# A change to a kernel

A Trainium2 kernel in raw Bass. Each change is traced through the code before it is run; then its result is given, and at the end why.

## The inputs

The reference program's inputs, by name, type and shape:

~~~text
x: float32 [6250, 256]
src: int32 [100000]
dst: int32 [100000]
L0_gnn_W_in: float32 [256, 256]
L0_gnn_b_in: float32 [256]
L0_gnn_W_out: float32 [256, 256]
L0_gnn_b_out: float32 [256]
L0_gnn_W_ih: float32 [768, 512]
L0_gnn_b_ih: float32 [768]
L0_gnn_W_hh: float32 [768, 256]
L0_gnn_b_hh: float32 [768]
L0_ffn_router_w1: float32 [256, 128]
L0_ffn_router_b1: float32 [128]
L0_ffn_router_w2: float32 [128, 6]
L0_ffn_router_b2: float32 [6]
L0_ffn_expert_w1: float32 [6, 256, 256]
L0_ffn_expert_b1: float32 [6, 256]
L0_ffn_expert_w2: float32 [6, 256, 256]
L0_ffn_expert_b2: float32 [6, 256]
L0_ffn_expert_w3: float32 [6, 256, 256]
L0_ffn_expert_b3: float32 [6, 256]
~~~

## The kernel

This version passes the check below. Parts that the changes do not touch are left out, as marked.

~~~python
from contextlib import ExitStack
import concourse.bass as bass
from concourse import mybir
F32 = mybir.dt.float32
F32R = mybir.dt.float32r
F16 = mybir.dt.float16
I32 = mybir.dt.int32
U16 = mybir.dt.uint16
U32 = mybir.dt.uint32
ALU = mybir.AluOpType
ACT = mybir.ActivationFunctionType
AX_X = mybir.AxisListType.X
P = 128
NODES = 6250
EDGES = 100000
D = 256
NB = 50
# ... lines 18 to 22 left out
LO_SCALE = 2048.0
# ... lines 24 to 27 left out
OH = 8
BATCHES = NS // BATCH
VISITS = BATCHES - 1 + NB
# ... lines 31 to 63 left out
ROW = D + 8
# ... lines 65 to 67 left out
STREAMS = 4
# ... lines 69 to 74 left out
def gnn_moe_program(nc, x, edges, w, out, table, lists, means, routed):
    ctx = ExitStack()
    with ctx:
        def sb(name, shape, dt):
            return ctx.enter_context(nc.sbuf_tensor(name, shape, dt))
# ... lines 80 to 86 left out
        zeros16 = sb("zeros16", [P, 512], F16)
# ... lines 88 to 159 left out
        late_at = region_at + 4 * late
        ln_h = [over(late_at + 4 * k * LB * D, [LB, D]) for k in range(2)]
        ln_split = [over(late_at + 4 * (2 + k) * LB * D, [LB, 2 * D], F16) for k in range(2)]
        assert late + 4 * LB * D <= at["live"]
        gather_row = [gather_row_0, sb("gather_row_1", [P, NS], I32)]
        receiver = [receiver_0, sb("receiver_1", [P, NS], F32)]
        neg_mean, square_sum, rstd, rstd_plus, rstd_big, mean_scaled, mean_big, root_a, root_b = [
            sb(n, [P, NB + 1], F32) for n in ("neg_mean", "square_sum", "rstd", "rstd_plus", "rstd_big", "mean_scaled",
                                              "mean_big", "root_a", "root_b")]
        spread_base = sb("spread_base", [P, NB], F16)
        ring_at = -(-nc.sbuf_base // 32) * 32
        ring = sb("ring", [P, RING, 2 * D], F16)
# ... lines 172 to 178 stand in the diff
        w_gate, gate_lo = twin_sb("w_gate", [P, 6, G3])
        gate_bias = sb("gate_bias", [4, G3 + D], F32)
        ring_words = ring[:].rearrange("p a b -> p (a b)").bitcast(F32)
        w_ih_raw = ring_words[:, 0:4 * G3].rearrange("p (a b) -> p a b", a=4)
        w_conv = ring_words[:, 4 * G3:4 * G3 + 4 * D].rearrange("p (a b) -> p a b", a=4)
        b_conv = sb("b_conv", [P, 8], F32)
        r_b1 = sb("r_b1", [P, 1], F32)
        r_w2 = sb("r_w2", [P, NE], F32)
        r_b2 = sb("r_b2", [P, 2, NE], F32)
        e_b1 = sb("e_b1", [P, NE, 2], F32)
        e_b2 = sb("e_b2", [P, NE, 2], F32)
        r_w1 = carve("dense", [2, P])
# ... lines 191 to 200 left out
        mean_a_t = carve("dense", [2, D])
# ... lines 202 to 222 left out
        rows = over(gate_hi_at, [2, STREAMS, 2, ROW])
# ... lines 224 to 241 left out
        logits = sb("logits", [P, 2, NE], F32)
        prob = sb("prob", [P, 2, 8], F32)
        top = sb("top", [P, 2, 8], F32)
        top_at = sb("top_at", [P, 2, 8], U32)
        rt = sb("rt", [P, 24], F32)
        coef_two = sb("coef_two", [P, 2, 2, NE], F32)
        place = sb("place", [P, 2, 2, NE], F32)
        place_two = sb("place_two", [P, 2, 2], F32)
        place_sum = sb("place_sum", [P, 2], F32)
        place_i = sb("place_i", [P, 3, 4], I32)
        place_at = sb("place_at", [P, 2, 4], F32)
        names = ("consts const_step spread_ready edges_in ln_mean ln_stats rows_scaled h_ready hi_ready split_ready table_stored "
# ... lines 254 to 260 stand in the diff
                 "new_ready xn_ready xn_turned xn_T_ready router_summed router_ready "
                 "logits_summed shifted_ready exp_ready prob_gap_ready gap_exp_ready coef_ready "
                 "gate_step norm_step ffn_step place_step route_consts places_summed places_read list_marked list_used "
                 "xn_landed out_landed trash_ready iters_ready feat_turned feat_ready l1_summed h1_ready "
                 "l2_summed h2_ready l3_summed biased w1_ready w2_ready result_ready result_free added list_copied list_picked").split()
        ln_in = [sem(f"ln_in{i}") for i in range(2)]
        spill_landed = [sem(f"spill_landed{i}") for i in range(2)]
        x_landed = [sem(f"x_landed{i}") for i in range(2)]
        S = {n: sem(n) for n in names}
        scatter_landed = sem("scatter_landed")
        ring_landed = [[sem(f"ring_landed{d}_{i}") for i in range(ring_slots[d] // BATCH)] for d in range(2)]
        store_landed = [sem(f"store_landed{i}") for i in range(2)]
        rows_in = [[sem(f"rows_in{i}_{k}") for k in range(STREAMS)] for i in range(2)]
        N_CONSTS = 21
        sums, counts = (banks[4], banks[6]), (banks[5], banks[7])
# ... lines 276 to 288 left out
        def _(pool):
# ... lines 290 to 302 left out
            g.memset(zeros16[:], 0.0).then_inc(c, 1)
# ... lines 304 to 380 left out
            def gather_tokens(i):
                par, k = i // STREAMS % 2, i % STREAMS
                for h in range(2):
                    g.indirect_dma_start(
                        out=rows[:, par, k, h, :], out_offset=None, in_=routed[:],
# ... lines 386 to 405 left out
        def _(sp):
# ... lines 407 to 413 left out
            for q in range(4):
                sp.dma_start(entries[:, q * (NS // 4):(q + 1) * (NS // 4)],
                             zeros16[:, 0:NS // 2].bitcast(I32)).then_inc(S["list_zeroed"], 16)
            for q in range(2):
                sp.dma_start(means[NP + q * P:NP + q * P + P, :], zeros16[:].bitcast(F32)
                             ).then_inc(S["list_zeroed"], 16)
                sp.dma_start(out[NP + q * P:NP + q * P + P, :], zeros16[:].bitcast(F32)
                             ).then_inc(S["list_zeroed"], 16)
                sp.dma_start(routed[NP + q * P:NP + q * P + P, 0:D], zeros16[:].bitcast(F32)
                             ).then_inc(S["list_zeroed"], 16)
                sp.dma_start(routed[NP + q * P:NP + q * P + P, D:ROW], zeros16[:, 0:2 * (ROW - D)].bitcast(F32)
# ... lines 425 to 459 left out
        def _(act):
# ... lines 461 to 483 left out
            def ln_sums(s_):
                k = s_ % 2
                act.wait_ge(ln_in[k], (s_ // 2 + 1) * 16)
                for t_ in range(LB):
                    col = s_ * LB + t_
                    ins = a.activation(ln_h[k][:, t_, :], ln_x[k][:, t_, :], ACT.Identity, scale=-1.0 / D,
# ... lines 490 to 497 left out
            def ln_rows(s_):
# ... lines 499 to 502 left out
                for t_ in range(LB):
                    col = s_ * LB + t_
                    ins = a.activation(ln_h[k][:, t_, :], ln_x[k][:, t_, :], ACT.Identity,
                                       scale=rstd_big[:, col:col + 1], bias=mean_big[:, col:col + 1])
                ins.then_inc(S["h_ready"], 1)
                act.wait_ge(S["h_ready"], s_ + 1)
                a.copy(ln_split[k][:, :, 0:D], ln_h[k]).then_inc(S["hi_ready"], 1)
            for s_ in range(LN_GROUPS):
                ln_sums(s_)
            act.wait_ge(S["fold_summed"], 1)
            a.copy(gate_bias[0:2, 0:2 * D], banks[0][0:2, 0:2 * D])
            a.copy(gate_bias[0:2, 2 * D:G3], banks[1][0:2, 0:D]).then_inc(S["bias_folded"], 1)
            act.wait_ge(S["fold_summed"], 2)
            for m in range(4):
                a.copy(w_gate[:, m, 0:2 * D], banks[2 + m][:, 0:2 * D])
                ins = a.copy(w_gate[:, m, 2 * D:G3], banks[6 + m // 2][:, m % 2 * D:m % 2 * D + D])
            ins.then_inc(S["fold_done"], 1)
# ... lines 520 to 529 stand in the diff
            def slot_steps(d, t, out_):
                a.activation(out_, iota_half, ACT.Sign, scale=-1.0, bias=slot_of[d][:, bass.ds(t, 1)]
                             ).then_inc(S["column_ready"], 1)
            act.wait_ge(S["half_ready"], 1)
            act.wait_ge(S["merged"], 2 * NB + 4)
            with act.Fori(0, SORT_GROUPS // SETS) as r:
                for g_ in range(SETS):
                    act.wait_ge(S["sort_used"], r * SETS + (g_ + 1))
                    act.sem_inc(S["turn"], 1)
# ... lines 539 to 546 stand in the diff
            def visit_step(j, b, past):
                at_ = b + j
                act.wait_ge(S["node_onehot_used"], at_ + (OH + 1 - SETS))
# ... lines 550 to 579 stand in the diff
            act.sem_inc(S["xn_landed"], 16)
            act.sem_inc(S["out_landed"], 16)
            out_pairs = out.rearrange("(q t p) d -> q p t d", t=2, p=P)
            routed_pairs = routed.rearrange("(q t p) d -> q p t d", t=2, p=P)
            def load_tile(r, o):
                jj, t_ = o % 2, r * 2 + o
                if not (isinstance(r, int) and o < 2):
                    act.wait_ge(S["tile_a_turned"], t_ - 1)
                    act.wait_ge(S["h_tile_ready"], t_ - 1)
                    act.sem_inc(S["turn"], 1)
                for tile, src_ in ((x_t, x_tiles), (mean_a_t, means_tiles)):
                    act.dma_start(tile[:, jj, :], src_[bass.ds(t_, 1), :, :].rearrange("a p d -> (a p) d")
                                  ).then_inc(x_landed[jj], 16)
            def node_rows(r, o):
                jj, t_ = o % 2, r * 2 + o
                act.wait_ge(x_landed[jj], r * 32 + (o // 2 * 32 + 32))
                act.sem_inc(S["turn"], 1)
                act.wait_ge(S["x_used"], t_ + 1)
                act.sem_inc(S["turn"], 1)
                a.activation(h_t[:, jj, :], x_t[:, jj, :], ACT.Identity, scale=rstd[:, bass.ds(t_, 1)],
                             bias=mean_scaled[:, bass.ds(t_, 1)])
                a.activation(xh_t[:, jj, :], x_t[:, jj, :], ACT.Identity, scale=rstd_plus[:, bass.ds(t_, 1)],
                             bias=mean_scaled[:, bass.ds(t_, 1)]).then_inc(S["h_tile_ready"], 1)
            def tile_a(r, o):
# ... lines 604 to 610 stand in the diff
            def new_values(r, o):
                act.wait_ge(S["pre_new_ready"], r * 2 + (o + 1))
                a.activation(new_t, gate_tmp, ACT.Tanh).then_inc(S["new_ready"], 1)
            def turned_pair(q):
                act.wait_ge(S["xn_turned"], q + 1)
                a.copy(xn_T.rearrange("p c (t m) -> p t c m", t=2),
                       turned[:].rearrange("p (t c m) -> p t c m", t=2, c=2)).then_inc(S["xn_T_ready"], 1)
            def routing(q):
                act.wait_ge(S["router_summed"], q + 1)
                a.activation(router_h, route_bank[:, 0:2 * P], ACT.Relu, bias=r_b1[:, 0:1]
                             ).then_inc(S["router_ready"], 1)
            def scores(q):
# ... lines 623 to 678 left out
                act.sem_inc(S["turn"], 1)
# ... lines 680 to 682 left out
            def hidden(i, k, e_, summed, bias, ready):
                act.wait_ge(summed, i + 1)
                act.sem_inc(S["turn"], 1)
# ... lines 686 to 689 left out
            def scale_result(i, par, k, e_):
                act.wait_ge(S["biased"], i + (STREAMS + 1))
                act.sem_inc(S["turn"], 1)
                for h in range(2):
                    ins = a.activation(result[:, k, h, :], result[:, k, h, :], ACT.Copy,
                                       scale=rows[:, par, k, h, bass.ds(e_ + D, 1)])
                ins.then_inc(S["result_ready"], 1)
            def expert_body(r, par, more):
                first = r * (2 * STREAMS) + par * STREAMS
                act.sem_inc(S["turn"], 1)
# ... lines 700 to 705 left out
                for k in range(STREAMS):
                    if more:
# ... lines 708 to 717 left out
        def _(v):
# ... lines 719 to 726 left out
            def inverse_root(chain, y, variance, v_, t_, parts=1):
                chain(e.tensor_scalar(v_, variance, 1.0 / parts, EPS, ALU.mult, ALU.add))
                chain(e.tensor_single_scalar(t_.bitcast(I32), v_.bitcast(I32), 1, ALU.arith_shift_right))
                chain(e.tensor_scalar(y.bitcast(I32), t_.bitcast(I32), -1.0, float(ROOT_SEED), ALU.mult, ALU.add))
                for _ in range(ROOT_STEPS):
                    chain(e.tensor_tensor(t_, y, y, ALU.mult))
                    chain(e.scalar_tensor_tensor(out=t_, in0=t_, scalar=-0.5, in1=v_, op0=ALU.mult, op1=ALU.mult))
                    chain(e.scalar_tensor_tensor(out=y, in0=t_, scalar=1.5, in1=y, op0=ALU.add, op1=ALU.mult))
            def row_scales():
# ... lines 736 to 738 left out
                e.tensor_scalar(rstd_big[:], rstd[:], LO_SCALE, None, ALU.mult)
                step(e.tensor_tensor(mean_scaled[:], neg_mean[:], rstd[:], ALU.mult))
                e.tensor_scalar(mean_big[:], mean_scaled[:], LO_SCALE, None, ALU.mult).then_inc(S["rows_scaled"], 1)
# ... lines 742 to 746 left out
            def positions(d):
# ... lines 748 to 754 left out
                step(e.scalar_tensor_tensor(out=s2, in0=v_, scalar=256.0, in1=s1, op0=ALU.mult, op1=ALU.add))
                step(e.scalar_tensor_tensor(out=payload[:, d, :], in0=s2, scalar=1.0, in1=valid,
                                            op0=ALU.add, op1=ALU.mult))
# ... lines 758 to 764 left out
                step(e.tensor_scalar(position, iota_cols[:, 0:NS], float(P), pad_position[:, 0:1], ALU.mult, ALU.add))
# ... lines 766 to 775 left out
                for h in range(2):
                    cols = slice(h * HS, h * HS + HS)
                    step(e.tensor_tensor_scan(prefix[:, cols], ones_wide, banks[h][:, 0:HS],
                                              prefix[:, HS - 1:HS] if h else 0.0, ALU.mult, ALU.add))
# ... lines 780 to 785 left out
                step(e.scalar_tensor_tensor(out=first_row[0:1, 0:NB], in0=base_row[0:1, 0:NB], scalar=float(P),
                                            in1=base_row[0:1, HALF:HALF + NB], op0=ALU.mult, op1=ALU.add))
# ... lines 788 to 790 left out
                step(e.scalar_tensor_tensor(out=bucket_base[:], in0=base_digit[:, 0:1], scalar=float(P),
                                            in1=base_digit[:, 1:2], op0=ALU.mult, op1=ALU.add))
# ... lines 793 to 822 left out
                if d == 0:
                    e.scalar_tensor_tensor(out=list_at, in0=s2, scalar=float(2 * NS), in1=s1,
                                           op0=ALU.mult, op1=ALU.add).then_inc(S["list_at_ready"], 1)
# ... lines 826 to 831 left out
            def sort_step(d, t, i, rows_, slots):
                for half, pay in ((0, pay_hi[d]), (1, pay_lo[d])):
                    ins = e.tensor_scalar(rows_(half), iota_cols[:, 0:P],
                                          row_of[d][:, bass.ds(t, 1)], pay[:, bass.ds(t, 1)],
                                          ALU.is_equal, ALU.mult)
                if not (i == 1 or (d == 0 and i in ACT_TILES)):
                    ins = e.tensor_scalar(slots, iota_cols[:], slot_of[d][:, bass.ds(t, 1)], 2.0,
                                          ALU.is_le, ALU.mult)
                ins.then_inc(S["sort_ready"], 1)
            def visit_sort(t, i, at_):
                buf = at_ * GROUP % SORT_BUFS + i
                sort_step(1, t, i, lambda half: row_payload[:, bass.ds(buf, 1), half * P:half * P + P
                                                            ].rearrange("p a m -> p (a m)"),
                          slot_step[:, bass.ds(buf, 1), :].rearrange("p a m -> p (a m)"))
            def visit_tiles(d, at_, past, more=None):
                if d == 0:
                    v.wait_ge(S["node_onehot_used"], at_ + (OH + 1 - SETS))
                    v.sem_inc(S["turn"], 1)
                    if more is not None:
                        visit_sort(at_ * VISIT_TILES + more, VISIT_TILES, at_)
                    for i in range(VISIT_TILES):
                        visit_sort(at_ * VISIT_TILES + past + i, i, at_)
            def decode(d):
# ... lines 855 to 863 left out
                v.sem_inc(S["owners_marked"], 1)
# ... lines 865 to 867 left out
                def difference(out_, bank, scale):
                    for h in range(2):
                        cols = slice(h * HS, h * HS + HS)
                        ins = e.tensor_scalar(step_gap[:, cols], bank[h][:, 1:HS + 1], scale, None, ALU.mult)
                    step(ins)
                    for h in range(2):
                        cols = slice(h * HS, h * HS + HS)
                        ins = e.scalar_tensor_tensor(out=out_[:, cols], in0=bank[h][:, 0:HS], scalar=scale,
                                                     in1=step_gap[:, cols], op0=ALU.mult, op1=ALU.subtract)
# ... lines 877 to 886 left out
                for h in range(2):
                    cols = slice(h * HS, h * HS + HS)
                    step(e.scalar_tensor_tensor(out=receiver[d][:, cols], in0=owners[h][:, 0:HS],
                                                scalar=float(KEY), in1=s2[:, cols], op0=ALU.mult, op1=ALU.add))
                v.sem_inc(S["receivers_ready"], 1)
                v.wait_ge(S["decoded"], d + 1)
            with v.Fori(0, SORT_GROUPS // SETS) as r:
                for g_ in range(SETS):
                    v.wait_ge(S["sort_used"], r * SETS + (g_ + 1))
                    v.sem_inc(S["turn"], 1)
                    for i in range(GROUP):
                        k = g_ * GROUP + i
                        sort_step(0, r * SORT_BUFS + k, i, lambda half: row_payload[:, k, half * P:half * P + P],
                                  slot_step[:, k, :])
            decode(0)
            def first_onehots(d, j, k, more=False, past=0):
                v.sem_inc(S["turn"], 1)
                lo = v.value_load(first_batch[0:1, d, bass.ds(j, 1)], min_val=0, max_val=BATCHES - 1)
                hi = v.value_load(first_batch[0:1, d, bass.ds(j + 1, 1)], min_val=0, max_val=BATCHES - 1)
                e.tensor_scalar(node_key[:, k, :], iota_cols[:, 0:P], bucket_key[:, bass.ds(j, 1)], None, ALU.add
                                ).then_inc(S["key_ready"], 1)
                v.wait_ge(S["key_ready"], j + (d * NB + 1))
                v.sem_inc(S["turn"], 1)
                def visit(b):
                    at_ = b + j
                    v.wait_ge(S["node_onehot_used"], at_ + (d * VISITS + 1))
                    v.sem_inc(S["turn"], 1)
                    e.tensor_tensor(
                        onehot_node[:, bass.ds((at_ + d * VISITS) % OH, 1), :, :].rearrange("p a s m -> p (a s) m"),
                        receiver[d][:, bass.ds(b * BATCH, BATCH)].rearrange("p (s o) -> p s o", o=1
                                                                            ).to_broadcast([P, BATCH, P]),
                        node_key[:, k:k + 1, :].to_broadcast([P, BATCH, P]),
                        ALU.is_equal).then_inc(S["node_onehot_ready"], 1)
                    return at_
                at_ = visit(lo)
                visit_tiles(d, at_, past, j if more else None)
                return lo, hi, visit
            def more_onehots(d, begun, past=0):
                lo, hi, visit = begun
                v.sem_inc(S["turn"], 1)
                with v.If(hi > lo):
# ... lines 928 to 958 stand in the diff
                    hi_, lo_, raw = weights[i_]
                    v.wait_ge(S["high_ready"], i_ + 1)
                    e.tensor_tensor(lo_, raw, hi_.bitcast(F32), ALU.subtract).then_inc(S["low_ready"], 1)
            e.memset(bias_pack.bitcast(F32), 0.0).then_inc(S["bias_clear"], 1)
            bucket_a(0, True)
# ... lines 964 to 974 stand in the diff
            n = {"gate_step": 0, "norm_step": 0, "ffn_step": 0, "place_step": 0}
            def link(ins, name, base):
                n[name] += 1
                ins.then_inc(S[name], 1)
                v.wait_ge(S[name], base + n[name])
            def tile_a_low(r, o):
                v.wait_ge(S["tile_a_hi"], r * 2 + (o + 1))
                e.tensor_tensor(tile_lo[:, 0:4, :], four(rz_bank), tile_hi[:, 0:4, :].bitcast(F32),
                                ALU.subtract).then_inc(S["tile_a_ready"], 1)
            def out_means(r, o):
                j = r * 2 + o
                v.wait_ge(S["bucket_done"], j + (NB + 1))
                e.tensor_scalar(inv_count[:, 0:1], counts[0][:, 0:1], 1.0, LO_SCALE, ALU.max, ALU.mult
                                ).then_inc(S["inv_step"], 1)
                e.tensor_scalar(flags[:, 0:2, 1:2], counts[0][:, 0:1].rearrange("p (a o) -> p a o", o=1).to_broadcast([P, 2, 1]),
                                1.0, None, ALU.min)
                v.wait_ge(S["inv_step"], j + (NB + 1))
# ... lines 992 to 1001 stand in the diff
                turned_b = two(turned[:, 0:D])
                n["gate_step"] += 1
                e.tensor_copy(tile_hi[:, 4:6, :], turned_b).then_inc(S["gate_step"], 1)
                e.tensor_copy(flags_T, turned[0:BIAS_ROWS, D:D + P])
                v.wait_ge(S["gate_step"], r * (2 * GATE_STEPS) + (o * GATE_STEPS + 1))
                e.tensor_tensor(tile_lo[:, 4:6, :], turned_b, tile_hi[:, 4:6, :].bitcast(F32), ALU.subtract
                                ).then_inc(S["tile_b_ready"], 1)
            def new_rows(r, o, between=None):
                jj, j1 = o % 2, r * 2 + (o + 1)
                base = r * (2 * GATE_STEPS) + o * GATE_STEPS
                def next_(ins):
# ... lines 1013 to 1016 left out
                next_(e.scalar_tensor_tensor(out=gate_tmp, in0=gates[:, 0:D], scalar=1.0,
                                             in1=n_bank[:, D:2 * D], op0=ALU.add, op1=ALU.mult))
                e.scalar_tensor_tensor(out=gate_tmp, in0=gate_tmp, scalar=0.5, in1=n_bank[:, 0:D],
                                       op0=ALU.mult, op1=ALU.add).then_inc(S["pre_new_ready"], 1)
                if between is not None:
# ... lines 1022 to 1024 left out
                next_(e.scalar_tensor_tensor(out=new_t, in0=gates[:, D:2 * D], scalar=1.0, in1=new_t,
                                             op0=ALU.add, op1=ALU.mult))
                v.wait_ge(S["out_landed"], r * 16 + (o // 2 * 16 + 16))
                v.sem_inc(S["turn"], 1)
                e.scalar_tensor_tensor(out=x1[:, jj, :], in0=new_t, scalar=0.5, in1=xh_t[:, jj, :],
                                       op0=ALU.mult, op1=ALU.add).then_inc(S["x_used"], 1)
# ... lines 1031 to 1038 left out
            def normalise(q):
# ... lines 1040 to 1042 left out
                v.sem_inc(S["turn"], 1)
# ... lines 1044 to 1050 left out
                v.sem_inc(S["turn"], 1)
                for jj in range(2):
                    ins = e.tensor_scalar(xn[:, jj, 0:D], x1[:, jj, :], ln_pair_mv[:, jj, 0:1],
                                          ln_pair_root[:, 0, jj:jj + 1], ALU.subtract, ALU.mult)
                ins.then_inc(S["xn_ready"], 1)
            def route(q):
# ... lines 1057 to 1068 left out
                next_(e.reciprocal(rt[:, 6:8], rt[:, 4:6]))
                next_(e.tensor_tensor(prob[:, :, 0:NE], prob[:, :, 0:NE],
                                      per_tile(rt[:, 6:8]).to_broadcast([P, 2, NE]), ALU.mult))
                v.sem_inc(S["turn"], 1)
# ... lines 1073 to 1077 left out
                v.sem_inc(S["turn"], 1)
# ... lines 1079 to 1088 left out
                next_(e.reciprocal(two(rt[:, 20:24])[:, :, 0], rt[:, 12:14]))
                next_(e.tensor_tensor(two(rt[:, 20:24])[:, :, 1], rt[:, 10:12], two(rt[:, 20:24])[:, :, 0], ALU.mult))
                next_(e.tensor_tensor(coef_two[:], coef_two[:],
                                      rt[:, 20:24].rearrange("p (a b o) -> p a b o", a=2, o=1
                                                             ).to_broadcast([P, 2, 2, NE]), ALU.mult))
# ... lines 1094 to 1097 left out
            def places(l, last=False):
# ... lines 1099 to 1109 left out
                next_(e.tensor_tensor(place[:, 1, :, :], place[:, 0, :, :], two(chosen), ALU.mult))
# ... lines 1111 to 1121 left out
            def list_onehots(l):
                v.wait_ge(S["list_used"], l + 1)
                v.sem_inc(S["turn"], 1)
                for c in range(2):
                    for tt in range(2):
                        k = c * 2 + tt
                        for half, pay in ((0, iota_lag[:, bass.ds(l * 2 + tt, 1)]), (1, lane_plus[:, 0:1])):
                            e.tensor_scalar(row_hot[:, k, half, :], iota_cols[:, 0:P], place_at[:, 1, k:k + 1], pay,
                                            ALU.is_equal, ALU.mult)
# ... lines 1131 to 1134 left out
                v.sem_inc(S["turn"], 1)
                return [v.value_load(first_batch[0:1, 1, bass.ds(j + i, 1)], min_val=0, max_val=BATCHES - 1)
                        for i in range(count)]
            def next_key(j, k):
                e.tensor_scalar(node_key[:, k, :], iota_cols[:, 0:P], bucket_key[:, bass.ds(j, 1)], None, ALU.add
                                ).then_inc(S["key_ready"], 1)
            def node_onehots(j, k, lo, hi):
                v.wait_ge(S["key_ready"], j + (NB + 1))
                v.sem_inc(S["turn"], 1)
                def visit(b):
                    at_ = b + j
                    v.wait_ge(S["node_onehot_used"], at_ + (VISITS + 1))
                    v.sem_inc(S["turn"], 1)
                    e.tensor_tensor(
# ... lines 1149 to 1152 left out
                        ALU.is_equal).then_inc(S["node_onehot_ready"], 1)
                visit(lo)
                v.sem_inc(S["turn"], 1)
# ... lines 1156 to 1201 left out
            def expert_tables():
# ... lines 1203 to 1209 left out
                step(e.tensor_tensor_scan(ends, one, count, 0.0, ALU.mult, ALU.add))
                e.tensor_scalar(weight, count, -2.0, float(REGION_COLS), ALU.mult, ALU.add)
                e.memset(pick, 0.0)
                step(e.tensor_scalar(column, iota_cols[:, 0:ITERS], 2.0, 1.0, ALU.mult, ALU.add))
                for x_ in range(NE - 1):
                    step(e.tensor_scalar(ge, iota_cols[:, 0:ITERS], ends[:, x_:x_ + 1], None, ALU.is_ge))
                    e.tensor_tensor(pick, pick, ge, ALU.add)
                    step(e.scalar_tensor_tensor(out=column, in0=ge, scalar=weight[:, x_:x_ + 1], in1=column,
                                                op0=ALU.mult, op1=ALU.add))
                step(e.tensor_copy(expert_of, pick))
                v.wait_ge(S["trash_ready"], 2)
                for n_ in range(LIST_PARTS):
                    for h in range(2):
                        ins = e.tensor_scalar(list_pick[:, n_, :, h], column, part_lane[:, n_, h:h + 1], None,
# ... lines 1224 to 1227 left out
            for n_ in range(LIST_PARTS):
                ins = e.tensor_copy(list_T[:, n_, :], list_bank[n_])
# ... lines 1230 to 1232 left out
            step(e.scalar_tensor_tensor(out=list_sum, in0=list_gap, scalar=float(P),
                                        in1=pick_bank[:, 2 * ITERS:4 * ITERS], op0=ALU.mult, op1=ALU.add))
            step(e.scalar_tensor_tensor(out=list_gap, in0=list_sum, scalar=0.0,
                                        in1=trash.rearrange("p a b -> p (a b)"), op0=ALU.is_equal, op1=ALU.mult))
# ... lines 1237 to 1240 left out
            def stage_weights(i, k, e_, layer, used, ready):
                if used is not None:
                    v.wait_ge(used, i - (STREAMS - 1))
                    v.sem_inc(S["turn"], 1)
# ... lines 1245 to 1248 left out
                v.sem_inc(S["turn"], 1)
                v.wait_ge(S["result_free"], i + 1)
                v.sem_inc(S["turn"], 1)
# ... lines 1252 to 1255 left out
                v.sem_inc(S["turn"], 1)
                return [v.value_load(expert_of[0:1, bass.ds(first + k, 1)], min_val=0, max_val=NE - 1)
                        for k in range(STREAMS)]
            def result_body(r, par, more):
                first = r * (2 * STREAMS) + par * STREAMS
                picks = expert_picks(first)
                if more:
                    later = expert_picks(first + STREAMS)
                    for layer, used, ready in ((0, S["l1_summed"], S["w1_ready"]), (1, S["l2_summed"], S["w2_ready"])):
                        for k in range(STREAMS):
                            stage_weights(first + (STREAMS + k), k, later[k], layer, used, ready)
                for k in range(STREAMS):
                    expert_result(first + k, k, picks[k])
            later = expert_picks(0)
            for layer, ready in ((0, S["w1_ready"]), (1, S["w2_ready"])):
                for k in range(STREAMS):
                    stage_weights(k, k, later[k], layer, None, ready)
# ... lines 1273 to 1278 left out
        def _(pe):
# ... lines 1280 to 1282 left out
            pe.sem_inc(S["node_onehot_used"], OH)
            pe.sem_inc(S["evac_done"], 2)
            pe.sem_inc(S["list_used"], 1)
            def fold_weights():
                pe.wait_ge(S["fold_in"], 11 * 16)
                bc = b_conv[:].rearrange("p (a c m) -> p a c m", a=2, c=2)
                for bank, lo_, hi_ in ((banks[0], 0, 2 * D), (banks[1], 2 * D, G3)):
                    for n_ in range(4):
                        ins = t.matmul(bank[0:2, 0:hi_ - lo_], bc[:, n_ // 2, n_ % 2, :], w_ih_raw[:, n_, lo_:hi_],
                                       start=(n_ == 0), stop=(n_ == 3))
# ... lines 1293 to 1302 left out
            for d in range(2):
# ... lines 1304 to 1308 left out
                for h in range(2):
                    t.matmul(banks[h][:, 0:HS], zeros16[:, 0:P], zeros16[:, 0:HS], start=True, stop=False,
                             skip_group_check=True)
                def count_buckets(buckets, buffers, ready):
                    for b, k in zip(buckets, buffers):
                        pe.wait_ge(S["onehot_ready"], ready + k)
                        for h in range(2):
                            ins = t.matmul(banks[h][:, 0:HS], pick_row[:, bass.ds(b + (P - NB), P)],
                                           slot_step[:, onehot_at + k, h * HS:h * HS + HS], start=False, stop=False,
                                           skip_group_check=True)
# ... lines 1319 to 1329 left out
                for n_ in range(2):
                    ins = t.matmul(banks[7][0:1, n_ * HALF:n_ * HALF + HALF], count_digits[:, n_:n_ + 1],
# ... lines 1332 to 1356 left out
            def sort_products(rows_, slots):
                for bank, half in ((sort_hi, 0), (sort_lo, 1)):
                    for h in range(2):
                        ins = t.matmul(bank[h][:, 0:HS + 1], rows_(half), slots(h), start=False, stop=False,
                                       skip_group_check=True)
                return ins
            def clear_sort():
                for bank in (*sort_hi, *sort_lo):
                    t.matmul(bank[:, 0:HS + 1], zeros16[:, 0:P], zeros16[:, 0:HS + 1], start=True, stop=False,
                             skip_group_check=True)
            pe.wait_ge(S["merged"], 2 * NB + 4)
            clear_sort()
            with pe.Fori(0, SORT_GROUPS // SETS) as r:
                for g_ in range(SETS):
                    for i in range(GROUP):
# ... lines 1372 to 1376 left out
                        ins = sort_products(lambda half: row_payload[:, k, half * P:half * P + P],
# ... lines 1378 to 1387 left out
            def sort_tile(t, i, at_):
# ... lines 1389 to 1392 left out
                return sort_products(lambda half: row_payload[:, bass.ds(buf, 1), half * P:half * P + P
                                                              ].rearrange("p a m -> p (a m)"),
                                     lambda h: slot_step[:, bass.ds(buf, 1), h * HS:h * HS + HS + 1
                                                         ].rearrange("p a m -> p (a m)"))
            pe.wait_ge(S["sort_used"], SORT_GROUPS + SETS)
            pe.sem_inc(S["sort_summed"], 1)
            mark_owners(0)
            pe.wait_ge(S["decoded"], 1)
            clear_sort()
            pe.wait_ge(S["receivers_ready"], 1)
            def bucket_batches(d, j, count):
                pe.sem_inc(S["turn"], 1)
                return [pe.value_load(first_batch[0:1, d, bass.ds(j + i, 1)], min_val=0, max_val=BATCHES - 1)
                        for i in range(count)]
# ... lines 1407 to 1413 stand in the diff
                def visit(b, frees):
                    at_ = b + j
                    pe.wait_ge(S["node_onehot_ready"], at_ + (d * VISITS + 1))
                    pe.wait_ge(S["rows_landed"], b + (d * BATCHES + 1))
                    pe.sem_inc(S["turn"], 1)
                    parts = ring_slots[d] // BATCH
                    buf, part = (at_ + d * VISITS) % OH, b % parts
                    batches = rings[d].rearrange("p (r s) m -> p r (s m)", r=parts)
# ... lines 1422 to 1429 stand in the diff
                            summed.then_inc(S["slot_done"], BATCH)
                    if d == 0:
                        for i in range(VISIT_TILES):
                            ins = sort_tile(at_ * VISIT_TILES + (past + i), i, at_)
                    ins.then_inc(S["node_onehot_used"], 1)
                past = j + 1 if more else MORE
                if more:
                    sort_tile((lo + j) * VISIT_TILES + j, VISIT_TILES, lo + j)
                with pe.If(hi > lo):
                    with pe.Fori(lo, hi) as b:
                        visit(b, True)
                visit(hi, False)
                t.matmul(counts[k][:, 0:1], zeros16[:, 0:P], ones_col[:], start=False, stop=True,
                         skip_group_check=True).then_inc(S["bucket_done"], 1)
            bucket_sum(0, 0, 0, True)
            for first, last, more in ((0, MORE // 2, True), (MORE // 2, NB // 2 - 1, False)):
                with pe.Fori(first, last) as r:
                    for k in (1, 0):
                        bucket_sum(0, r * 2 + (2 - k), k, more)
            bucket_sum(0, NB - 1, 1)
            pe.wait_ge(S["node_onehot_used"], OH + VISITS)
            pe.sem_inc(S["sort_summed"], 1)
            mark_owners(1)
            pe.wait_ge(S["bucket_done"], NB)
            pe.sem_inc(S["slot_done"], BATCH)
            pe.wait_ge(S["small_in"], 6 * 16)
            pe.wait_ge(S["experts_in"], 5 * 16)
            pe.wait_ge(S["low_ready"], 2)
            pe.wait_ge(S["route_consts"], 10)
            def product(o, left, right, first, last):
                (a_hi, a_lo), (b_hi, b_lo) = left, right
                t.matmul(o, a_hi, b_hi, start=first, stop=False, skip_group_check=True)
                t.matmul(o, a_hi, b_lo, start=False, stop=False, skip_group_check=True)
                return t.matmul(o, a_lo, b_hi, start=False, stop=last, skip_group_check=True)
            def turn_a(r, o):
                jj = o % 2
                pe.wait_ge(S["h_tile_ready"], r * 2 + (o + 1))
                if o > 0:
                    pe.wait_ge(S["rz_ready"], r * 2 + o)
                for c in range(2):
                    t.transpose(rz_bank[:, c * P:c * P + P], mean_a_t[:, jj, c * P:c * P + P], ident[:])
# ... lines 1471 to 1473 left out
            def turn_b(r, o):
                pe.wait_ge(S["evac_done"], r * 2 + (NB + 3 + o))
                for c in range(2):
                    t.transpose(turned[:, c * P:c * P + P], mean_b[:, c * P:c * P + P], ident[:])
                pe.wait_ge(S["flags_ready"], r * 2 + (o + 1))
                t.transpose(turned[:, D:D + P], flags[:].rearrange("p a b -> p (a b)"), ident[:]).then_inc(S["tile_b_turned"], 1)
            order = ((0, 0), (1, 1), (2, 4), (3, 5), (4, 2), (5, 3))
            def rz_products(r, o, part):
                if part == 0:
# ... lines 1483 to 1485 left out
                for n_ in (range(4), range(4, 6))[part]:
                    src_, wt = order[n_]
                    product(rz_bank[:], (tile_hi[:, src_, :], tile_lo[:, src_, :]),
                            (gate_hi[:, wt, 0:2 * D], gate_lo[:, wt, 0:2 * D]), n_ == 0, False)
                if part == 1:
                    t.matmul(rz_bank[:], flags_T, bias_pack[:, 0:2 * D], start=False, stop=True, skip_group_check=True
                             ).then_inc(S["rz_summed"], 1)
            def n_products(r, o, part):
                if part == 0 and o > 0:
                    pe.wait_ge(S["pre_new_ready"], r * 2 + o)
                for n_ in (range(4), range(4, 6))[part]:
                    src_, wt = order[n_]
                    cols = slice(D, 2 * D) if wt >= 4 else slice(0, D)
                    product(n_bank[:, cols], (tile_hi[:, src_, :], tile_lo[:, src_, :]),
                            (gate_hi[:, wt, 2 * D:G3], gate_lo[:, wt, 2 * D:G3]), n_ == 0, False)
                if part == 1:
                    t.matmul(n_bank[:], flags_T, bias_pack[:, 2 * D:G3 + D], start=False, stop=True,
                             skip_group_check=True).then_inc(S["n_summed"], 1)
# ... lines 1504 to 1521 left out
            def ranks(l):
                pe.wait_ge(S["coef_ready"], l + 1)
                t.matmul(route_bank[:, RANKS:RANKS + 2 * NE], rank_lower, chosen, start=True, stop=False,
                         skip_group_check=True)
                t.matmul(route_bank[:, RANKS + NE:RANKS + 2 * NE], ones_square, chosen[:, 0:NE], start=False,
                         stop=False, skip_group_check=True)
                for tt in range(2):
                    ins = t.matmul(route_bank[:, TOTALS:TOTALS + NE], ones_square, chosen[:, tt * NE:tt * NE + NE],
                                   start=False, stop=(tt == 1), skip_group_check=True)
                ins.then_inc(S["places_summed"], 1)
            def list_tiles(l):
                pe.wait_ge(S["list_marked"], l + 1)
                for k in range(4):
                    for n_ in range(LIST_PARTS):
                        ins = t.matmul(list_bank[n_], col_hot[:, k, n_ * P:n_ * P + P],
                                       row_hot[:, k, :, :].rearrange("p a m -> p (a m)"), start=False,
                                       stop=False, skip_group_check=True)
                ins.then_inc(S["list_used"], 1)
            def clear_list():
                for bank, n_ in ((banks[6], 2), (banks[7], 1)):
                    t.matmul(bank[:, 0:n_ * 2 * P], zeros16[:, 0:P], zeros16[:, 0:n_ * 2 * P], start=True, stop=False,
                             skip_group_check=True)
# ... lines 1544 to 1583 left out
            for half in range(2):
                for n_ in range(LIST_PARTS):
                    ins = t.matmul(pick_bank[:, half * 2 * ITERS:(half + 1) * 2 * ITERS],
                                   list_T[:, n_, half * P:half * P + P],
                                   list_pick[:, n_, :, :].rearrange("p i h -> p (i h)"),
                                   start=(n_ == 0), stop=(n_ == LIST_PARTS - 1))
            ins.then_inc(S["list_picked"], 1)
            pe.wait_ge(S["iters_ready"], 1)
            def turn_rows(i, par, k, landed, copied):
                pe.wait_ge(rows_in[par][k], landed)
                pe.sem_inc(S["turn"], 1)
                if copied is not None:
                    pe.wait_ge(S["feat_ready"], copied)
                    pe.sem_inc(S["turn"], 1)
                for h in range(2):
                    for c in range(2):
                        ins = t.transpose(feat_bank[k % 2][:, (2 * h + c) * P:(2 * h + c + 1) * P],
                                          rows[:, par, k, h, c * P:c * P + P], ident[:])
                ins.then_inc(S["feat_turned"], 1)
            def to_hidden(i, k, n_, right, ready, staged, summed):
                pe.wait_ge(ready, i + 1)
                pe.sem_inc(S["turn"], 1)
                pe.wait_ge(staged, i + 1)
                pe.sem_inc(S["turn"], 1)
                for m in range(2):
                    for c in range(2):
                        ins = t.matmul(stream_bank[k][:, m * 2 * P:(m + 1) * 2 * P],
                                       w_stage[:, k, n_, c, m * P:m * P + P], right[:, k, c, :],
                                       start=(c == 0), stop=(c == 1))
                ins.then_inc(summed, 1)
            def to_rows(i, k, e_):
                pe.wait_ge(S["h2_ready"], i + 1)
                pe.sem_inc(S["turn"], 1)
# ... lines 1617 to 1622 left out
            def expert_body(r, par, more):
                first = r * (2 * STREAMS) + par * STREAMS
                pe.sem_inc(S["turn"], 1)
# ... lines 1626 to 1629 left out
                    pe.sem_inc(S["turn"], 1)
# ... lines 1631 to 1633 left out
                for k in range(STREAMS):
                    to_rows(first + k, k, picks[k])
                    if more:
# ... lines 1637 to 1679 left out
~~~

## The check

Each version is built for the chip and then run in the instruction-level simulator with its race detector on. The run must end, and the outputs must be finite and agree with the reference within bounds. A version can fail by a data race, a semaphore race, a deadlock, NaN or inf, wrong values, a read of memory that it has not written, or a refusal by the build. The simulator fills memory that was never written with NaN and refuses most reads of bytes that still belong to an earlier tile. The race detector takes semaphore waits and drains, with what follows from them, as order. Queue order serves between TensorE's matmuls and transposes, except in the row-tile case below; on another engine it does not order a compute instruction's write after an earlier compute instruction's read, whatever the distance. It also counts as data races, when nothing orders them, two engines on one PSUM bank and 32-partition quadrant, reads included; two matmuls from different row tiles of one tiling mode into one bank and quadrant; and two Pool instructions in which different Q7 cores both read or both write the same 16 partitions, the cores being counted from each operand's start partition. A wait on an engine's compute instruction covers its earlier compute instructions. Most reads of SBUF or PSUM bytes last written under another tensor's name are refused, padding included.

## Change 1, to the kernel above

~~~diff
--- before.py
+++ after.py
@@ -172,7 +172,6 @@
         rings = (ring[:], over(region_at + 4 * LIVE, [WIDE_RING, 2 * D], F16))
         ring_slots = (RING, WIDE_RING)
         inv_count = sb("inv_count", [P, 4], F32)
-        hi_mean = sb("hi_mean", [P, D], F32)
         mean_b = sb("mean_b", [P, D], F32)
         has_edge = sb("has_edge", [P, NB], F32)
         w_gate_at = -(-nc.sbuf_base // 32) * 32
@@ -254,7 +253,7 @@
                  "dve_step onehot_ready onehot_used slots16_ready slot_prefix_ready base_ready "
                  "list_at_ready list_zeroed list_in  merged sort_ready sort_used sort_summed column_ready half_ready receivers_ready "
                  "decoded  turn owners_marked owners_summed rows_landed slot_done "
-                 "node_onehot_used key_ready node_onehot_ready bucket_done inv_ready hi_mean_ready "
+                 "node_onehot_used key_ready node_onehot_ready bucket_done inv_ready  "
                  "inv_step evac_done fold_in fold_zero small_in fold_summed bias_folded fold_done experts_in x_used "
                  "bias_clear high_ready low_ready h_tile_ready tile_a_turned tile_a_hi tile_a_ready "
                  "tile_b_turned tile_b_ready flags_ready rz_summed n_summed rz_ready pre_new_ready "
@@ -520,10 +519,11 @@
             act.wait_ge(S["rows_scaled"], 1)
             for s_ in range(LN_GROUPS):
                 ln_rows(s_)
-            def hi_mean_step(q, k):
+            def scaled_mean(q, k, dest):
                 act.wait_ge(S["inv_ready"], q)
-                a.activation(hi_mean[:], sums[k][:, 0:D], ACT.Copy, scale=inv_count[:, 1:2]
-                             ).then_inc(S["hi_mean_ready"], 1)
+                act.sem_inc(S["turn"], 1)
+                a.activation(dest, sums[k][:, 0:D], ACT.Copy, scale=inv_count[:, 2 * k + 1:2 * k + 2]
+                             ).then_inc(S["evac_done"], 1)
             means_tiles = means.rearrange("(j p) d -> j p d", p=P)
             for k in range(2):
                 act.sem_inc(spill_landed[k], 16)
@@ -539,8 +539,10 @@
                     for k in ACT_TILES:
                         slot_steps(0, r * SORT_BUFS + (g_ * GROUP + k), slot_step[:, g_ * GROUP + k, :])
             act.wait_ge(S["decoded"], 1)
-            def spill_mean(j, k):
-                hi_mean_step(j + 1, k)
+            def spill_mean(j, k, spilled):
+                act.wait_ge(spill_landed[k], spilled * 16 + 16)
+                act.sem_inc(S["turn"], 1)
+                scaled_mean(j + 1, k, mean_a_t[:, k, :])
                 act.wait_ge(S["evac_done"], j + 3)
                 act.dma_start(means_tiles[bass.ds(j, 1), :, :].rearrange("a p d -> (a p) d"),
                               mean_a_t[:, k, :]).then_inc(spill_landed[k], 16)
@@ -550,30 +552,30 @@
                 act.sem_inc(S["turn"], 1)
                 slot_steps(1, at_ * VISIT_TILES + (past + 1),
                            slot_step[:, bass.ds(at_ * GROUP % SORT_BUFS + 1, 1), :].rearrange("p a m -> p (a m)"))
-            def bucket_steps(j, k, more, later=True):
+            def bucket_steps(j, k, more, spilled=None):
                 act.sem_inc(S["turn"], 1)
                 lo = act.value_load(first_batch[0:1, 0, bass.ds(j, 1)], min_val=0, max_val=BATCHES - 1)
                 hi = act.value_load(first_batch[0:1, 0, bass.ds(j + 1, 1)], min_val=0, max_val=BATCHES - 1)
                 past = j + 1 if more else MORE
                 visit_step(j, lo, past)
-                if later:
-                    spill_mean(j - 1, 1 - k)
+                if spilled is not None:
+                    spill_mean(j - 1, 1 - k, spilled)
                 act.sem_inc(S["turn"], 1)
                 with act.If(hi > lo):
                     with act.Fori(lo + 1, hi + 1) as b:
                         visit_step(j, b, past)
-            bucket_steps(0, 0, True, False)
+            bucket_steps(0, 0, True)
             for n_ in range(4):
                 with act.Fori(SPLIT_PAIRS[n_], min(SPLIT_PAIRS[n_ + 1], NB // 2 - 1)) as r:
                     for k in (1, 0):
-                        bucket_steps(r * 2 + (2 - k), k, n_ < 3)
+                        bucket_steps(r * 2 + (2 - k), k, n_ < 3, r)
                 if n_ == 0:
                     act.wait_ge(S["experts_in"], 5 * 16)
                     act.wait_ge(S["bias_clear"], 1)
                 for hi_, lo_, raw in weights[SPLIT_WEIGHTS[n_]:SPLIT_WEIGHTS[n_ + 1]]:
                     a.copy(hi_, raw).then_inc(S["high_ready"], 1)
-            bucket_steps(NB - 1, 1, False)
-            spill_mean(NB - 1, 1)
+            bucket_steps(NB - 1, 1, False, NB // 2 - 1)
+            spill_mean(NB - 1, 1, NB // 2 - 1)
             for k in range(2):
                 act.wait_ge(spill_landed[k], NB // 2 * 16 + 16)
             x_tiles = x.rearrange("(j p) d -> j p d", p=P)
@@ -604,7 +606,10 @@
                 act.wait_ge(S["tile_a_turned"], r * 2 + (o + 1))
                 a.copy(tile_hi[:, 0:4, :], four(rz_bank)).then_inc(S["tile_a_hi"], 1)
             def out_mean(r, o):
-                hi_mean_step(r * 2 + (NB + o + 1), 0)
+                if not (isinstance(r, int) and r * 2 + o == 0):
+                    act.wait_ge(S["tile_b_turned"], r * 2 + o)
+                    act.sem_inc(S["turn"], 1)
+                scaled_mean(r * 2 + (NB + o + 1), 0, mean_b[:])
             def rz_values(r, o):
                 act.wait_ge(S["rz_summed"], r * 2 + (o + 1))
                 a.activation(gates, rz_bank[:], ACT.Tanh, scale=0.5).then_inc(S["rz_ready"], 1)
@@ -928,31 +933,21 @@
                     with v.Fori(lo + 1, hi + 1) as b:
                         at_ = visit(b)
                         visit_tiles(d, at_, past)
-            def bucket_mean(d, j, k, dest):
-                v.wait_ge(S["bucket_done"], j + (d * NB + 1))
+            def bucket_share(j, k):
+                v.wait_ge(S["bucket_done"], j + 1)
                 e.tensor_scalar(has_edge[:, bass.ds(j, 1)], counts[k][:, 0:1], 1.0, None, ALU.min)
-                e.tensor_scalar(inv_count[:, 0:1], counts[k][:, 0:1], 1.0, LO_SCALE, ALU.max, ALU.mult
+                e.tensor_scalar(inv_count[:, 2 * k:2 * k + 1], counts[k][:, 0:1], 1.0, LO_SCALE, ALU.max, ALU.mult
                                 ).then_inc(S["inv_step"], 1)
-                v.wait_ge(S["inv_step"], j + (d * NB + 1))
-                e.reciprocal(inv_count[:, 1:2], inv_count[:, 0:1]).then_inc(S["inv_ready"], 1)
-                v.wait_ge(S["inv_ready"], j + (d * NB + 1))
-                v.wait_ge(S["hi_mean_ready"], j + (d * NB + 1))
-                e.scalar_tensor_tensor(out=dest, in0=sums[k][:, D:2 * D], scalar=inv_count[:, 1:2],
-                                       in1=hi_mean[:], op0=ALU.mult, op1=ALU.add).then_inc(S["evac_done"], 1)
+                v.wait_ge(S["inv_step"], j + 1)
+                e.reciprocal(inv_count[:, 2 * k + 1:2 * k + 2], inv_count[:, 2 * k:2 * k + 1]).then_inc(S["inv_ready"], 1)
             def bucket_a(j, more):
                 past = j + 1 if more else MORE
                 begun = first_onehots(0, j, 0, more, past)
                 more_onehots(0, begun, past)
-            def mean_a(j, k, spilled):
-                v.wait_ge(spill_landed[k], spilled * 16 + 16)
-                v.sem_inc(S["turn"], 1)
-                bucket_mean(0, j, k, mean_a_t[:, k, :])
-                v.wait_ge(S["evac_done"], j + 3)
-                v.sem_inc(S["turn"], 1)
-            def next_bucket(j, k, more, spilled):
+            def next_bucket(j, k, more):
                 past = j + 1 if more else MORE
                 begun = first_onehots(0, j, k, more, past)
-                mean_a(j - 1, 1 - k, spilled)
+                bucket_share(j - 1, 1 - k)
                 more_onehots(0, begun, past)
             def split_low(first, last):
                 for i_ in range(first, last):
@@ -964,11 +959,11 @@
             for n_ in range(4):
                 with v.Fori(SPLIT_PAIRS[n_], min(SPLIT_PAIRS[n_ + 1], NB // 2 - 1)) as r:
                     for k in (1, 0):
-                        next_bucket(r * 2 + (2 - k), k, n_ < 3, r)
+                        next_bucket(r * 2 + (2 - k), k, n_ < 3)
                 if n_ > 0:
                     split_low(SPLIT_WEIGHTS[n_ - 1], SPLIT_WEIGHTS[n_])
-            next_bucket(NB - 1, 1, False, NB // 2 - 1)
-            mean_a(NB - 1, 1, NB // 2 - 1)
+            next_bucket(NB - 1, 1, False)
+            bucket_share(NB - 1, 1)
             decode(1)
             v.sem_inc(S["x_used"], CREDIT)
             v.wait_ge(S["small_in"], 6 * 16)
@@ -992,10 +987,6 @@
                 e.reciprocal(inv_count[:, 1:2], inv_count[:, 0:1]).then_inc(S["inv_ready"], 1)
                 e.tensor_copy(flags[:, 0:2, 0:1], has_edge[:, bass.ds(j, 1)].rearrange("p (a o) -> p a o", o=1
                                                                             ).to_broadcast([P, 2, 1])).then_inc(S["flags_ready"], 1)
-                v.wait_ge(S["inv_ready"], j + (NB + 1))
-                v.wait_ge(S["hi_mean_ready"], j + (NB + 1))
-                e.scalar_tensor_tensor(out=mean_b[:], in0=sums[0][:, D:2 * D], scalar=inv_count[:, 1:2],
-                                       in1=hi_mean[:], op0=ALU.mult, op1=ALU.add).then_inc(S["evac_done"], 1)
             def tile_b(r, o):
                 n["gate_step"] = 0
                 v.wait_ge(S["tile_b_turned"], r * 2 + (o + 1))
@@ -1407,7 +1398,7 @@
             def bucket_sum(d, j, k=0, more=False, ends=None):
                 lo, hi = ends if ends is not None else bucket_batches(d, j, 2)
                 pe.wait_ge(S["evac_done"], j + (d * (NB + 1) + 1))
-                t.matmul(sums[k][:, :], zeros16[:, 0:P], zeros16[:], start=True, stop=False,
+                t.matmul(sums[k][:, 0:D], zeros16[:, 0:P], zeros16[:, 0:D], start=True, stop=False,
                          skip_group_check=True)
                 t.matmul(counts[k][:, 0:1], zeros16[:, 0:P], ones_col[:], start=True, stop=False,
                          skip_group_check=True)
@@ -1422,8 +1413,10 @@
                     hots = onehot_node[:].rearrange("p r s m -> p r (s m)")
                     for q in range(BATCH):
                         oh = hots[:, bass.ds(buf, 1), q * P:q * P + P].rearrange("p a m -> p (a m)")
-                        rows = batches[:, bass.ds(part, 1), q * 2 * D:(q + 1) * 2 * D].rearrange("p a m -> p (a m)")
-                        summed = t.matmul(sums[k][:, :], oh, rows, start=False, stop=False, skip_group_check=True)
+                        for half in range(2):
+                            rows = batches[:, bass.ds(part, 1), (2 * q + half) * D:(2 * q + half + 1) * D
+                                           ].rearrange("p a m -> p (a m)")
+                            summed = t.matmul(sums[k][:, 0:D], oh, rows, start=False, stop=False, skip_group_check=True)
                         ins = t.matmul(counts[k][:, 0:1], oh, ones_col[:], start=False, stop=False,
                                        skip_group_check=True)
                         if q == BATCH - 1 and frees:
~~~

### Trace

1. The diff, in order.
   - `hi_mean` ([P, D] F32, SBUF) and the semaphore `hi_mean_ready` are removed.
   - ACT: `hi_mean_step` becomes `scaled_mean(q, k, dest)`, which reads `sums[k][:, 0:D]` and `inv_count[:, 2k+1]`, writes `dest`, and increments `evac_done`.
   - ACT: `spill_mean` takes over the wait on `spill_landed[k]`. `bucket_steps` passes `spilled`.
   - ACT: `out_mean` writes `mean_b` after a wait on `tile_b_turned`.
   - DVE: `bucket_mean` and `mean_a` become `bucket_share`, with `inv_count` columns 2k and 2k+1. Its wait on `evac_done` goes.
   - DVE: `out_means` loses its last two waits and the combining instruction.
   - PE: `sums[k]` is cleared over 0:D only, and two 256-column matmuls accumulate into the same columns.

2. Arithmetic. Does adding the two fp16 halves in one accumulator keep the value? The old result was `sums[k][:, D:2 * D]` times `inv_count[:, 1:2]` plus `hi_mean`, where `hi_mean` was the first half times the same scale. Both halves had one scale, 1/(2048·max(count,1)), so scale·(hi+lo) is the same sum. Slices at D=256: q=0 gives 0:256 and 256:512; q=1 gives 512:768 and 768:1024; in general they are the two halves of the old `q * 2 * D:(q + 1) * 2 * D`. Values agree apart from fp32 order.

3. PSUM flags. The clear uses `start=True` over 0:256. The Trainium skill's PSUM page says `first_mm` clears bits over the whole 2 KiB bank and then sets those of the written columns. All later matmuls with `start=False` go to 0:256, so they add to zeros. Columns 256:512 stay unwritten by this code, and both printed readers of them are removed. Each output is 256 fp32, within a bank.

4. ACT's read of `sums[k]`. Is it ordered after PE? `act.wait_ge(S["inv_ready"], q)` with q=j+1 follows the DVE reciprocal, which follows `v.wait_ge(S["bucket_done"], j + 1)`. That increment is on the last counts matmul, after both halves of every visit. For j=0, q=1; for j=25, q=26; for j=49, q=50. The chain closes the read.

5. PE's reuse of `sums[k]` and `counts[k]`. `evac_done` starts at 2. Bucket 2 waits for 3, so bucket 0 has been evacuated by ACT. Bucket 49 waits for 50, so buckets 0 to 47 have. DVE's count reads precede `inv_ready`, which ACT waited for, so `evac_done` covers them too. In the second pass bucket 0 waits for 52 = 2+50, and bucket j for 52+j. No needed term is missing.

6. `inv_count` reuse. Can DVE overwrite column 1 while ACT reads it for bucket 0? Bucket 2's write waits for `bucket_done` 3; PE reached that after `evac_done` 3, which is ACT's activation of bucket 0. Bucket 1 uses columns 2 and 3, within the [P, 4] tensor. In the second pass only columns 0 and 1 serve, and `bucket_sum(1, 0)` waits for all 50 evacuations. The reciprocal's input is closed by `v.wait_ge(S["inv_step"], j + 1)`, which also covers the earlier `has_edge` write.

7. `mean_a_t` against its spill DMA. In loop trip r, k=1 gives j=2r+1, so bucket 2r goes to slot 0 with a wait for 16r+16. At r=0 the credit of 16 satisfies it; at r=12 it is 208, twelve DMAs; at r=23 it is 384. The tail handles buckets 48 and 49 with `NB // 2 - 1` = 24, needing 400, the credit plus 24 earlier stores. The DMA itself waits for `evac_done` j+3 = 2 + (j+1), which includes ACT's own write. ACT also inherits DVE's earlier accesses to these bytes through `inv_ready`.

8. Deadlock in the first pass. ACT issues `visit_step(j, lo)` before `spill_mean(j-1)`, and DVE issues the first one-hots of j before `bucket_share(j-1)`. PE needs only earlier steps to finish bucket j-1. DVE no longer waits for ACT inside the share, so the former two-way exchange became one-way.

9. `mean_b`. Now ACT writes it while PE transposes it. For j>0, `act.wait_ge(S["tile_b_turned"], r * 2 + o)` demands j finished tiles, and that increment is on the last transpose of the tile, so it covers the two reads. For j=0 no read precedes. `turn_b` waits for `evac_done` j+NB+3, exactly ACT's increment for this tile. Could the added wait hang? The old DVE write of `mean_b` already had to follow the preceding transposes, and DVE's `tile_b` waits for the same semaphore; it asks only for the preceding tile.

10. Removed waits on DVE. The wait for `evac_done` j+3 protected the single `inv_count` and `hi_mean`; doubled columns and step 6 replace that. In `out_means`, `has_edge` and `flags` still have `inv_step`, `flags_ready` and the `tile_b_turned` wait.

11. One side effect of that removal needs a test: before, `decode(1)` began only after bucket 49 had left bank 6; now ACT may still read banks 4 and 6. Does PE write those banks before `bucket_sum(1, 0)` waits for 52? `mark_owners(1)` and the call of `clear_list()` (banks 6 and 7) are the candidates. The banks of `owners`, the waits of `mark_owners` and the place of that call are left out. `turn_a` waits for `h_tile_ready`, which follows ACT's last spill. Nothing printed shows an unordered write; this remains open.

12. Legality and space. ScalarE may read PSUM and write fp32 SBUF, and a [P, 1] scale pointer is allowed, as the Trainium skill's ScalarE page states. Removing `hi_mean` frees 1024 bytes per partition. `evac_done` moves wholly to ACT apart from PE's initial credit.

13. Weighing. The printed counts, buffer reuse and values all close. The riskiest new access is ACT's late read of `sums[1]` for bucket 49, closed against the next accumulation by `pe.wait_ge(S["evac_done"], j + (d * (NB + 1) + 1))`. The remaining danger is a data race with an unseen bank 4 or 6 write around `decode(1)`. The forecast is a pass, with that race as the chief alternative.

Verdict before the run: it passes the check (chance of passing: 60 in 100).

### Result

The version failed with a data race.

~~~text
PsumBankConflict: PSUM bank conflict (core 0): PE WRITE(bank2) and the earlier Activation READ(bank2) both use PSUM bank 4, partitions 0-31, and nothing orders them: the earlier instruction is Activation instruction #756 and engine PE is only synchronized with Activation instructions through #755.
Prior Instruction I-8665 : ACT Activation out=[dt.float32@dense_20224_107_set:[[512, 128], [1, 256]]] in=[dt.float32@bank2_set:[[1024, 128], [1, 256]], 0, dt.float32@inv_count_set+1:[[4, 128], [1, 1]], 0] func=ActivationFunctionType.Copy  update:S[evac_done]++1
Current Instruction I-19414 :  PE Matmult wait:S[owners_marked]>=2 out=[dt.float32@bank2_set:[[1024, 128], [1, 392]]] in=[dt.float16@live_38120_87_set:[[1568, 50], [1, 392]], dt.float16@ones16_set:[[128, 50], [1, 128]]] start_tensor_calc=True stop_tensor_calc=False tile_size=(64, 128) tile_position=(0, 0) 
~~~

## Trying a fix

Step 11 left exactly this open: Activation #756 reads bank2 (PSUM bank 4), PE's matmul behind `owners_marked` >= 2 writes it, and PE knows Activation only through #755. The deleted DVE wait on `evac_done` had ordered them; restoring it once before `decode(1)` covers both banks.

~~~diff
--- before.py
+++ after.py
@@ -965,4 +965,6 @@
             next_bucket(NB - 1, 1, False)
             bucket_share(NB - 1, 1)
+            v.wait_ge(S["evac_done"], NB + 2)
+            v.sem_inc(S["turn"], 1)
             decode(1)
             v.sem_inc(S["x_used"], CREDIT)
~~~

PE's credit of 2 plus ACT's 50 evacuations gives 52 = `NB + 2`, so `owners_marked` again follows both last reads, of banks 4 and 6. ACT needs only `inv_ready` 50, already issued by `bucket_share(NB - 1, 1)`, and its landed spills, so the wait should not hang. The next `evac_done` increment follows a later DVE reciprocal. What remains is a hidden second fault, such as the order of `out_mean`'s new wait among left-out calls. Chance of passing: 84 in 100.

The patched version passed the check.

The pass confirms that the restored wait closes the reported conflict; the patched version was not run on a chip. It cures the fault and keeps the change. It gives up the overlap of ACT's last evacuations with the start of `decode(1)`. The printed code shows a later place too: on DVE, just before `v.sem_inc(S["owners_marked"], 1)`, for d=1. That place was not run, and it holds only if the left-out lines 855 to 863 of `decode` do not touch banks 4 and 6. Bank 6 was not tested on its own.

## Why change 1 failed

The check's rule decides: two engines on one PSUM bank and quadrant need order, reads included. Before the change `mean_a`'s wait on `evac_done` stood ahead of the `owners_marked` increment on DVE's queue. So did `bucket_mean`'s wait on `hi_mean_ready`, which followed ACT's old read of `sums[k]`; the change deleted both. A chip can be harmed too: the Trainium skill's PSUM page says a same-bank collision returns wrong data with an error, and a late read would see marks instead of sums. Whether the two meet in time is not run.

The trace in hindsight. Step 10 gave only part of what was lost: it said the removed wait "protected the single `inv_count` and `hi_mean`". That wait also stood before `decode(1)`, hence before `owners_marked`. Step 11 did see the gap and named `mark_owners(1)`, then left it open with "Nothing printed shows an unordered write"; step 13 kept it as the chief alternative but still forecast a pass.

Printed lines allowed more. In first-pass visits `sort_products` fills four banks (`sort_hi`, `sort_lo`) while `sums` and `counts` hold banks 4 to 7, so all eight are in use. `decode` reads `owners` from two banks, and its `difference` steps, presumably on the sorted banks (the calls are left out), come after `owners_marked` in the text. `owners` therefore very likely reuses two of banks 4 to 7. PE's last `evac_done` wait before `mark_owners(1)` is bucket 49's, for 50 = 2+48, so buckets 48 and 49 stayed uncovered, and the missing 52 was countable.

Step 5's "No needed term is missing" was false: it counted only `bucket_sum`. Step 13's "The printed counts, buffer reuse and values all close" was false for the same reuse. Step 13 closed bucket 49's read against the next accumulation; the reported read is of `sums[0]`, for bucket 48, and for that one `mark_owners(1)` comes sooner.

To carry over. When a bank's evacuation moves to another engine, list every later access to that bank by any other engine, reads included, not just the next accumulation, and check that the order before each still implies the moved read has ended. A wait deleted on the old engine may have carried that order through a semaphore incremented later on its queue.
